# A change to a kernel

A Trainium2 kernel in raw Bass. Each change is traced through the code before it is run; then its result is given, and at the end why.

## The inputs

From the reference program:

~~~python
kernel_name = 'mk_gnn_preln_d2_gnn_r64_d02b62'
~~~

The reference program's inputs, by name, type and shape:

~~~text
x: float32 [50000, 128]
src: int32 [25000]
dst: int32 [25000]
edge_attr_128: float32 [25000, 128]
L0_gnn_W_pre: float32 [128, 256]
L0_gnn_b_pre: float32 [128]
L0_gnn_W_post: float32 [128, 1664]
L0_gnn_b_post: float32 [128]
L0_gnn_W_lin: float32 [128, 128]
L0_gnn_b_lin: float32 [128]
L1_gnn_W1: float32 [256, 256]
L1_gnn_b1: float32 [256]
L1_gnn_W2: float32 [256, 128]
L1_gnn_b2: float32 [128]
~~~

## The kernel

This version passes the check below. Parts that the changes do not touch are left out, as marked.

~~~python
import math
import concourse.bass as bass
from concourse import mybir
ALU = mybir.AluOpType
ACT = mybir.ActivationFunctionType
F32 = mybir.dt.float32
BF16 = mybir.dt.bfloat16
F32R = mybir.dt.float32r
I32 = mybir.dt.int32
P = 128
TILES = 4
CHUNK = P * TILES
LN_EPS = 1e-5
STD_EPS = 1e-5
FAR = 1 << 20
RESET = -3.0e38
AGGS = 4
SCALERS = 3
MX, MN, ME, SD = range(AGGS)
def build(nc, x, src, dst, edge_attr, w_pre, b_pre, w_post, b_post, w_lin, b_lin, w1, b1, w2, b2, out):
    N, F = x.shape
    E = src.shape[0]
    HID = w1.shape[1]
    assert F == P and HID == 2 * P and N >= CHUNK and N < FAR
    NODE_CHUNKS = -(-N // CHUNK)
    EDGE_CHUNKS = -(-E // CHUNK)
    ROWS = 2 * EDGE_CHUNKS
    RW = 2 * P
# ... lines 29 to 33 left out
    keepm_row = nc.dram_tensor("keepm_row", [ROWS * RW], F32, kind="Internal").ap()
    reset_row = nc.dram_tensor("reset_row", [ROWS * RW], BF16, kind="Internal").ap()
    lift_row = nc.dram_tensor("lift_row", [ROWS * RW], BF16, kind="Internal").ap()
    inv_row = nc.dram_tensor("inv_row", [ROWS * RW], F32, kind="Internal").ap()
    table = nc.dram_tensor("table", [N, 2 * P], F32, kind="Internal").ap()
# ... lines 39 to 41 left out
    bank = [nc.alloc_psum_tensor(f"bank{i}", [P, CHUNK], F32) for i in range(8)]
    comb_blocks = [((b - 1) // AGGS, (b - 1) % AGGS,
                    bank[1 + b // 4][:, b % 4 * P:(b % 4 + 1) * P] if b < 12 else bank[0][:, 3 * P:4 * P])
                   for b in range(1, 1 + AGGS * SCALERS)]
    sems = {}
    def sem(name):
        if name not in sems:
            sems[name] = nc.alloc_semaphore(name)
        return sems[name]
    ident = sb("ident", [P, P])
# ... lines 52 to 55 left out
    part_sum = sb("part_sum", [P, SCALERS, P])
    ws_t = sb("ws_t", [P, P])
    wd_t = sb("wd_t", [P, P])
    comb_x = sb("comb_x", [P, P])
    comb_hi = sb("comb_hi", [P, AGGS, SCALERS, P], F32R)
    comb_lo = sb("comb_lo", [P, AGGS, SCALERS, P], F32R)
    comb_sd = sb("comb_sd", [P, SCALERS, P])
    w1_hi = sb("w1_hi", [P, HID], F32R)
    w1_lo = sb("w1_lo", [P, HID], F32R)
    w2_sb = sb("w2_sb", [P, 2, P])
    w1_attr = sb("w1_attr", [P, HID])
# ... lines 67 to 73 left out
    acc_seed = sb("acc_seed", [P, SCALERS * P])
    b_pre_wide = sb("b_pre_wide", [P, P])
    lone_const = sb("lone_const", [P, TILES, P])
    lone_std = sb("lone_std", [P, SCALERS, P])
# ... lines 78 to 80 left out
    dst_i = hd_flat[:, 0:RW + 2].bitcast(I32)
    dst_f = hd_flat[:, RW + 2:2 * RW + 4]
    src_i = hd_flat[:, 2 * RW + 4:3 * RW + 4].bitcast(I32)
    runs = sb("runs", [P, 5, 2, CHUNK])
    work = runs[:, 0:4].rearrange("p q b (n w) -> p (q b n) w", w=RW)
    pos_i = work[:, 15, :].bitcast(I32)
    first = work[:, 0, :]
    final = work[:, 1, :]
    pos1 = work[:, 2, :]
# ... lines 90 to 93 left out
    row_carry = sb("row_carry", [1, P])
    carry_col = sb("carry_col", [P, 1])
    count = work[:, 6, :]
    inv_count = sb("inv_count", [P, RW])
    keepm_sb = sb("keepm_sb", [P, RW])
    keep_sb = sb("keep_sb", [P, RW], BF16)
    reset_sb = sb("reset_sb", [P, RW], BF16)
    lift_sb = sb("lift_sb", [P, RW], BF16)
    far_sb = work[:, 7, :]
    far_diff = work[:, 8, :]
    far_pick = work[:, 9, :]
    to_turn = work[:, 10:15, :]
    index = sb("index", [P, 3, ROWS, 2], I32)
    scale = sb("scale", [P, 3, ROWS, 2])
# ... lines 108 to 128 left out
    nx = sb("nx", [P, 4, TILES, P])
    xdc = sb("xdc", [P, 2, TILES, P])
    nxc = xdc
# ... lines 132 to 143 left out
    w1_sb = run_attr.rearrange("p b (k h) -> p (b k) h", h=HID)[:, 0:2, :]
# ... lines 145 to 151 left out
    x1 = nx[:, 0:2]
    off2 = nx[:, 2]
# ... lines 154 to 165 left out
    N_LO, N_HI, N_LOOP = -6, NODE_CHUNKS + 3, 6
    N_LOOPS = (NODE_CHUNKS - 7 - N_LOOP) // NU
# ... lines 168 to 170 left out
    def run_passes(eng, node_step, edge_step, first_step=N_LO, edge_loop=True):
        for k in range(first_step, N_LOOP):
            node_step(k, 0)
        with eng.Fori(0, N_LOOPS) as i:
            for u in range(NU):
                node_step(N_LOOP + u, i)
        for k in range(N_LOOP + N_LOOPS * NU, N_HI):
            node_step(k, 0)
            if E_LO <= k - N_HI + 1 < 0:
                edge_step(k - N_HI + 1, 0)
        if not edge_loop:
            for k in range(0, E_HI):
                edge_step(k, 0)
            return
        for k in range(0, E_LOOP):
            edge_step(k, 0)
        with eng.Fori(0, E_LOOPS) as i:
            for u in range(EU):
                edge_step(E_LOOP + u, i)
        for k in range(E_LOOP + E_LOOPS * EU, E_HI):
            edge_step(k, 0)
    def node(c):
        return 0 <= c < NODE_CHUNKS
    def edge(c):
        return 0 <= c < EDGE_CHUNKS
    def node_rows(ap, c, i):
        base = min(c * CHUNK, N - CHUNK) + i * (NU * CHUNK)
        return ap[bass.ds(base, CHUNK), :].rearrange("(p j) f -> p j f", j=TILES)
# ... lines 199 to 204 stand in the diff
            sp.dma_start(dst_i[0:1, 1:RW + 2], bass.AP(tensor=d, offset=0, ap=[[RW + 1, 1], [1, RW + 1]])).then_inc(e, 16)
            sp.dma_start(dst_i[1:FULL_ROWS, :],
                         bass.AP(tensor=d, offset=RW - 1, ap=[[RW, FULL_ROWS - 1], [1, RW + 2]])).then_inc(e, 16)
            sp.dma_start(dst_i[FULL_ROWS:ROWS, 0:REST + 1],
                         bass.AP(tensor=d, offset=FULL_ROWS * RW - 1, ap=[[REST + 1, 1], [1, REST + 1]])).then_inc(e, 16)
# ... lines 210 to 215 stand in the diff
            sp.dma_start(w2_sb[:], w2.rearrange("(k p) h -> p k h", p=P)).then_inc(w, 16)
            for j in range(TILES):
                sp.dma_start(b2_all[:, j, :], b2.rearrange("(a f) -> a f", a=1).to_broadcast([P, P])).then_inc(w, 16)
            r = sem("rows_out")
# ... lines 220 to 227 left out
            def node_step(k, i):
                if k == 0:
                    sp.wait_ge(sem("masks_done"), 1)
                    sp.dma_start(keep_row.rearrange("(r w) -> r w", w=RW), keep_sb[0:ROWS, :]).then_inc(r, 16)
                    sp.dma_start(keepm_row.rearrange("(r w) -> r w", w=RW), keepm_sb[0:ROWS, :]).then_inc(r, 16)
                    sp.dma_start(reset_row.rearrange("(r w) -> r w", w=RW), reset_sb[0:ROWS, :]).then_inc(r, 16)
                    sp.dma_start(lift_row.rearrange("(r w) -> r w", w=RW), lift_sb[0:ROWS, :]).then_inc(r, 16)
                    sp.dma_start(inv_row.rearrange("(r w) -> r w", w=RW), inv_count[0:ROWS, :]).then_inc(r, 16)
                first = N_LOOP + N_LOOPS * NU
                if first <= k < first + 4:
                    if k == first:
# ... lines 239 to 245 stand in the diff
                        sp.wait_ge(sem("n_norm1_pool"), c - 3 + NU * i)
                        sp.wait_ge(sem("n_xc"), c - 3 + NU * i)
                    sp.dma_start(nx[:, c % 4], node_rows(x, c, i)).then_inc(sem(f"n_in{c % 4}"), 16)
                c = k
                if node(c):
                    sp.wait_ge(sem("n_norm1"), c + 1 + NU * i)
                    sp.wait_ge(sem("n_norm1_act"), c + 1 + NU * i)
                    sp.wait_ge(sem("n_norm1_pool"), c + 1 + NU * i)
                    sp.wait_ge(sem("n_x1"), c + 1 + NU * i)
                    if c == NODE_CHUNKS - 1:
                        sp.wait_ge(sem(f"n_tabled{(c - 1) % 4}"), 16 * ((c - 1) // 4 + 1))
                    sp.dma_start(node_rows(table, c, i), rows[:, c % 4]).then_inc(sem(f"n_tabled{c % 4}"), 16)
                c = k - 3
                if node(c):
                    sp.wait_ge(sem("n_out"), c + 1 + NU * i)
                    if c == NODE_CHUNKS - 1:
                        sp.wait_ge(sem(f"n_stored{(c - 1) % 2}"), 16 * ((c - 1) // 2 + 1))
                    sp.dma_start(node_rows(out, c, i), nout[:, c % 2]).then_inc(sem(f"n_stored{c % 2}"), 16)
            def edge_step(k, i):
# ... lines 265 to 289 left out
            run_passes(sp, node_step, edge_step)
        @block.gpsimd
        def _(pool):
            fixed = sem("ident_ready")
            pool.memset(ident[:], 0.0).then_inc(sem("ident_zero"), 1)
            pool.iota(pos_i, pattern=[[1, RW]], base=1, channel_multiplier=RW).then_inc(sem("pos_ready"), 1)
# ... lines 296 to 302 stand in the diff
                    pool.wait_ge(sem("n_x1"), c + 1 + NU * i)
                    if c >= 4:
                        pool.wait_ge(sem("n_out"), c - 3 + NU * i)
                    if c == 0:
                        pool.wait_ge(sem("weights_in"), 16 * 7)
                    pool.tensor_tensor(nx1b[:, c % 4], nx1[:, c % 4], b2_all[:], ALU.add).then_inc(sem("n_x1b"), 1)
                c = k + 2
                if node(c):
                    pool.wait_ge(sem(f"n_in{c % 4}"), 16 * (c // 4 + 1) + 16 * i)
                    if c >= 2:
                        pool.wait_ge(sem("n_x1"), c - 1 + NU * i)
                    pool.wait_ge(sem("n_rs1"), c + 1 + NU * i)
# ... lines 315 to 325 stand in the diff
                if c >= 1:
                    pool.wait_ge(sem(f"e_paused{n}"), c)
                pool.memset(pause_go[:, n:n + 1], 0.0).then_inc(sem(f"e_paused{n}"), 1)
            def column(which, c, j):
                return index[:, which, 2 * c + j // 2, j % 2:j % 2 + 1]
            def gather_tile(c, j):
                s = c % 4
                for which, to, of in ((0, hs, table_halves), (1, rows, table)):
                    pool.indirect_dma_start(
                        out=to[:, s, j, :], out_offset=None, in_=of,
# ... lines 336 to 358 left out
            def scatter(c):
# ... lines 360 to 363 left out
                for j in range(TILES):
                    if j == 2:
                        go(5, c, None, 0)
                    pool.indirect_dma_start(
                        out=out, out_offset=bass.IndirectOffsetOnAxis(ap=column(2, c, j), axis=0),
                        in_=eout[:, c % 2, j, :], in_offset=None,
                        bounds_check=N - 1, oob_is_err=False).then_inc(sem(f"e_scattered{c % 4}"), 16)
            def edge_step(k, i):
# ... lines 372 to 375 left out
            run_passes(pool, node_step, edge_step, edge_loop=False)
# ... lines 377 to 379 left out
        def _(pe):
            pe.wait_ge(sem("ident_ready"), 1)
            pe.wait_ge(sem("turn_in"), 16 * 2)
            pe.transpose(bank[0][:, 0:P], w_lin_sb[:], ident[:])
            pe.transpose(bank[0][:, P:2 * P], w_pre_sb[:, 0:P], ident[:])
            pe.transpose(bank[0][:, 2 * P:3 * P], w_pre_sb[:, P:2 * P], ident[:]).then_inc(sem("weights_turned"), 1)
# ... lines 386 to 388 left out
            for s, a, block_psum in comb_blocks:
                b = 1 + s * AGGS + a
                mm = pe.matmul(block_psum, w_post_sb[:, b * P:(b + 1) * P], w_lin_t[:], start=True, stop=True)
            mm.then_inc(sem("comb_ready"), 1)
            for s in range(SCALERS):
                for a in (MX, MN, ME):
                    b = 1 + s * AGGS + a
                    mm = pe.matmul(bank[5][:, (1 + s) * P:(2 + s) * P], w_post_sb[:, b * P:(b + 1) * P], w_lin_t[:],
                                   start=(a == MX), stop=(a == ME))
            mm.then_inc(sem("part_sum_psum"), 1)
# ... lines 399 to 422 stand in the diff
                if node(c):
                    pe.wait_ge(sem("n_norm1"), c + 1 + NU * i)
                    pe.wait_ge(sem("n_norm1_act"), c + 1 + NU * i)
# ... lines 426 to 428 left out
                    for j in range(TILES):
                        mm = pe.transpose(bank[0][:, j * P:(j + 1) * P], nh[:, c % 4, j, :], ident[:])
                    mm.then_inc(sem("n_turn1"), 1)
                c = k - 1
                if node(c):
# ... lines 434 to 436 left out
                    for j in range(TILES):
                        mm = pe.transpose(bank[2][:, j * P:(j + 1) * P], nh2[:, c % 2, j, :], ident[:])
                    mm.then_inc(sem("n_turn2"), 1)
                c = k - 3
                if node(c):
# ... lines 442 to 444 left out
                    for j in range(TILES):
                        for m in range(2):
                            mm = pe.matmul(bank[5][:, j * P:(j + 1) * P], nut[:, c % 2, m, j * P:(j + 1) * P], w2_sb[:, m, :],
                                           start=(m == 0), stop=(m == 1))
                    mm.then_inc(sem("n_out_psum"), 1)
                c = k + 1
                if node(c):
# ... lines 452 to 454 left out
                    for j in range(TILES):
                        mm = pe.matmul(bank[1][:, j * P:(j + 1) * P], nht[:, c % 2, j * P:(j + 1) * P], comb_x[:],
                                       start=True, stop=True)
                    mm.then_inc(sem("n_y_psum"), 1)
                c = k - 2
                if node(c):
                    pe.wait_ge(sem("n_h2l"), c + 1 + NU * i)
                    if c == 0:
                        pe.wait_ge(sem("seed_ready"), 2)
                        pe.wait_ge(sem("turned_out"), 4)
                        pe.wait_ge(sem("w1_ready"), 1)
                        pe.wait_ge(sem("weights_in"), 16 * 7)
                    for m in range(2):
# ... lines 468 to 470 left out
                        pe.matmul(bank[6 + m][:], w1_lo[:, cols], nh2t[:, c % 2, :], start=True, stop=False)
                        pe.matmul(bank[6 + m][:], w1_hi[:, cols], nh2t[:, c % 2, :], start=False, stop=False)
                        pe.matmul(bank[6 + m][:], w1_hi[:, cols], nh2l[:, c % 2, :], start=False, stop=True).then_inc(sem("n_u_psum"), 1)
            def layer0(c, j, i):
# ... lines 475 to 477 left out
                for a in (MX, MN, ME, SD):
                    hi, lo = agg_hi[:, c % 2, a, cols], agg_lo[:, c % 2, a, cols]
                    w_hi, w_lo = (w[:, a].rearrange("p s f -> p (s f)") for w in (comb_hi, comb_lo))
                    if j == 0:
                        pe.wait_ge(sem(f"e_hi{a}"), c + 1 + EU * i)
                    pe.matmul(acc[:, 0:SCALERS * P], hi, w_lo, start=False, stop=False, skip_group_check=True)
                    pe.matmul(acc[:, 0:SCALERS * P], hi, w_hi, start=False, stop=False, skip_group_check=True)
                    if j == 0:
                        pe.wait_ge(sem(f"e_lo{a}"), c + 1 + EU * i)
                    mm = pe.matmul(acc[:, 0:SCALERS * P], lo, w_hi, start=False, stop=(a == SD), skip_group_check=True)
                mm.then_inc(sem("e_layer0"), 1)
            def open_sums():
                pe.wait_ge(sem("n_out"), NODE_CHUNKS)
                pe.wait_ge(sem("n_ut"), 2 * NODE_CHUNKS)
                for acc in (bank[5], bank[6]):
                    mm = pe.matmul(acc[:, 0:SCALERS * P], ident[:], comb_sd[:].rearrange("p s f -> p (s f)"),
                                   start=True, stop=True, skip_group_check=True)
                mm.then_inc(sem("e_sums_open"), 1)
            def turn_sender(c, i):
# ... lines 497 to 501 left out
                for j in range(TILES):
                    mm = pe.transpose(bank[0][:, j * P:(j + 1) * P], hs[:, c % 4, j, :], ident[:])
                mm.then_inc(sem("e_turned_s"), 1)
            def turn_receiver(c, i):
# ... lines 506 to 512 left out
                for j in range(TILES):
                    mm = pe.transpose(bank[1][:, j * P:(j + 1) * P], hd[:, c % 4, j, :], ident[:])
                mm.then_inc(sem("e_turned_d"), 1)
            def turn_attr(c, i):
# ... lines 517 to 521 left out
                for j in range(TILES):
                    mm = pe.transpose(bank[2][:, j * P:(j + 1) * P], attr[:, c % 2, j, :], ident[:])
                mm.then_inc(sem("e_turned_attr"), 1)
# ... lines 525 to 534 left out
            def turn_normed(c, i, last):
                pe.wait_ge(sem("e_norm2"), c + 1 + EU * i)
                if last and c >= 1:
                    pe.wait_ge(sem("e_h2l"), c + EU * i)
                if not last:
                    pe.wait_ge(sem("e_hst"), c + 4 + EU * i)
                for j in range(TILES):
                    mm = pe.transpose(bank[0][:, j * P:(j + 1) * P], h2[:, c % 2, j, :], ident[:])
                mm.then_inc(sem("e_turned2"), 1)
            def hidden(m, b, c, i):
# ... lines 545 to 553 left out
                pe.matmul(bank[b][:], w1_attr[:, cols], run_attr[:, c % 2, :], start=True, stop=False)
                pe.matmul(bank[b][:], w1_lo[:, cols], h2t[:, c % 2, :], start=False, stop=False)
                pe.matmul(bank[b][:], w1_hi[:, cols], h2t[:, c % 2, :], start=False, stop=False)
                pe.wait_ge(sem("e_h2l"), c + 1 + EU * i)
                pe.matmul(bank[b][:], w1_hi[:, cols], h2l[:, c % 2, :], start=False,
                          stop=True).then_inc(sem("e_u_psum"), 1)
            def outputs(c, i):
                pe.wait_ge(sem("e_ut"), 2 * (c + 1) + 2 * EU * i)
                pe.wait_ge(sem("e_b2"), c + 1 + EU * i)
                for j in range(TILES):
                    for m in range(2):
                        mm = pe.matmul(bank[7][:, j * P:(j + 1) * P], ut[:, c % 2, m, j * P:(j + 1) * P], w2_sb[:, m, :],
                                       start=False, stop=(m == 1), skip_group_check=True)
                mm.then_inc(sem("e_out_psum"), 1)
            def edge_step(k, i):
# ... lines 569 to 587 left out
                if behind:
                    hidden(0, 7, k - 1, i)
                    hidden(1, 1, k - 1, i)
                if have:
# ... lines 592 to 598 stand in the diff
            act.dma_start(w_lin_sb[:], w_lin).then_inc(t, 16)
            act.dma_start(w_pre_sb[:], w_pre).then_inc(t, 16)
            act.dma_start(w_post_sb, w_post).then_inc(sem("post_in"), 16)
            with nc.allow_non_contiguous_dma(reason="a bias as one value per partition"):
# ... lines 603 to 618 stand in the diff
                    act.wait_ge(sem("n_mv2"), c + 1 + NU * i)
                    if c >= 2:
                        act.wait_ge(sem("n_rs2"), c - 1 + NU * i)
                    act.activation(nsd2[:, c % 2, :], nmv2[:, c % 2, :, 1], ACT.Sqrt, bias=eps_col[:]).then_inc(sem("n_sd2"), 1)
                c = k + 1
                if node(c):
# ... lines 625 to 629 left out
                if node(c):
# ... lines 631 to 635 left out
                if node(c):
# ... lines 637 to 639 left out
                    act.activation(nsd1[:, c % 2, :], nmv1[:, c % 4, :, 1], ACT.Sqrt, bias=eps_col[:]).then_inc(sem("n_sd1"), 1)
                c = k
                if node(c):
# ... lines 643 to 646 left out
                    for j in range(TILES):
                        last = act.activation(nh2[:, b, j, :], nx1[:, c % 4, j, :], ACT.Identity,
                                              scale=nrs2[:, b, j:j + 1], bias=nms2[:, b, j:j + 1])
                    last.then_inc(sem("n_norm2"), 1)
                c = k + 2
                if node(c):
# ... lines 653 to 656 left out
                    act.activation(nh[:, c % 4, 1, :], nx[:, c % 4, 1, :], ACT.Identity,
                                   scale=nrs1[:, c % 4, 1:2], bias=nms1[:, c % 4, :]).then_inc(sem("n_norm1_act"), 1)
                c = k - 2
                if node(c):
                    for m in range(2):
# ... lines 662 to 664 left out
                        act.activation(nut[:, c % 2, m, :], bank[6 + m][:], ACT.Relu, bias=b1_col[:, m:m + 1]).then_inc(sem("n_ut"), 1)
            def squares(c, i):
# ... lines 667 to 670 left out
                else:
                    act.wait_ge(sem("n_xc"), NODE_CHUNKS)
                    act.wait_ge(sem("n_norm1"), NODE_CHUNKS)
                    act.wait_ge(sem("n_norm1_pool"), NODE_CHUNKS)
                for j in range(TILES):
                    last = act.activation(off2[:, j, :], x1[:, b, j, :], ACT.Square, bias=neg2[:, b, j:j + 1],
                                          accum_out=sq2[:, b, j:j + 1])
                last.then_inc(sem("e_sq2"), 1)
            def spread(c, i):
# ... lines 680 to 682 left out
                act.activation(sd2[:, c % 2, :], sq2[:, c % 2, :], ACT.Sqrt, bias=eps_col[:], scale=1.0 / P).then_inc(sem("e_sd2"), 1)
# ... lines 684 to 695 left out
            def normalise(c, i):
# ... lines 697 to 700 left out
                for j in range(TILES):
                    last = act.activation(h2[:, b, j, :], x1[:, b, j, :], ACT.Identity,
                                          scale=rs2[:, b, j:j + 1], bias=ms2[:, b, j:j + 1])
                last.then_inc(sem("e_norm2"), 1)
# ... lines 705 to 714 left out
            def high_part(a, made, rows, c, i):
# ... lines 716 to 718 left out
                act.activation(agg_hi[:, c % 2, a, :], rows, ACT.Copy).then_inc(sem(f"e_hi{a}"), 1)
# ... lines 720 to 724 left out
            def hidden(m, b, c, i):
# ... lines 726 to 728 left out
                act.activation(ut[:, c % 2, m, :], bank[b][:], ACT.Relu, bias=b1_col[:, m:m + 1]).then_inc(sem("e_ut"), 1)
            def seed(c, j, i):
# ... lines 731 to 736 left out
                act.activation(bank[5 + j % 2][:, 0:SCALERS * P], acc_seed[:], ACT.Copy).then_inc(sem("e_seeded"), 1)
            def scale_attr(c, i):
# ... lines 739 to 741 left out
                for j in range(TILES):
                    last = act.activation(attr[:, c % 2, j, :], attr[:, c % 2, j, :], ACT.Copy,
                                          scale=factor[:, c % 4, 2, j:j + 1])
                last.then_inc(sem("e_attr_scaled"), 1)
            def out_bias(c, i):
                act.wait_ge(sem("e_ut"), 2 * c + 1 + 2 * EU * i)
                act.activation(bank[7][:], b2_all[:].rearrange("p j f -> p (j f)"), ACT.Copy).then_inc(sem("e_b2"), 1)
# ... lines 749 to 751 left out
            def deviation(c, i):
                act.wait_ge(sem("e_var_pos"), c + 1 + EU * i)
                act.activation(var[:], var[:], ACT.Sqrt, bias=eps_col[:]).then_inc(sem("e_std"), 1)
            def edge_step(k, i):
# ... lines 756 to 789 left out
                if ahead:
                    deviation(k + 1, i)
                    high_part(SD, "e_std", var[:], k + 1, i)
                if edge(k + 2):
                    message_squared(k + 2, i)
# ... lines 795 to 801 stand in the diff
            done = [0]
            def after(ins):
                ins.then_inc(chain, 1)
                done[0] += 1
                dve.wait_ge(chain, done[0])
            dve.memset(dst_i, FAR)
            dve.memset(src_i, 0).then_inc(sem("pad_written"), 1)
            dve.memset(eps_col[:], LN_EPS).then_inc(sem("eps_ready"), 1)
            log2 = math.log(2.0)
            for s, v in enumerate((1.0, log2, 1.0 / log2)):
                last = dve.memset(lone_std[:, s, :], math.sqrt(STD_EPS) * v)
            last.then_inc(sem("lone_std_ready"), 1)
            R = slice(0, ROWS)
            dve.wait_ge(sem("weights_turned"), 1)
# ... lines 816 to 839 stand in the diff
                    dve.wait_ge(sem(f"n_in{s}"), 16 * (c // 4 + 1) + 16 * i)
                    for j in range(TILES):
                        last = dve.bn_stats(nbn1[:, b, j, :], nx[:, s, j, :])
                    last.then_inc(sem("n_bn1"), 1)
                if node(k):
# ... lines 845 to 848 left out
                    dve.reciprocal(nrs2[:, b, :], nsd2[:, b, :]).then_inc(sem("n_rs2"), 1)
                if node(k + 3):
                    dve.wait_ge(sem("n_bn1"), k + 4 + NU * i)
                if node(k + 2):
                    c = k + 2
                    dve.wait_ge(sem("n_rs1"), c + 1 + NU * i)
                    dve.scalar_tensor_tensor(nms1[:, c % 4, :], nmv1[:, c % 4, 1, 0:1], -1.0, nrs1[:, c % 4, 1:2],
                                             ALU.mult, ALU.mult).then_inc(sem("n_ms1"), 1)
                if node(k + 3):
                    c, b = k + 3, (k + 3) % 2
                    for j in range(TILES):
                        last = dve.bn_aggr(nmv1[:, c % 4, j, :], nbn1[:, b, j, :])
                    last.then_inc(sem("n_mv1"), 1)
                if node(k + 2):
# ... lines 863 to 866 left out
                    dve.tensor_scalar(nh[:, c % 4, 0, :], nx[:, c % 4, 0, :], nmv1[:, c % 4, 0, 0:1], nrs1[:, c % 4, 0:1],
                                      ALU.subtract, ALU.mult).then_inc(sem("n_norm1"), 1)
                if node(k):
                    b = k % 2
                    dve.wait_ge(sem("n_rs2"), k + 1 + NU * i)
                    dve.scalar_tensor_tensor(nms2[:, b, :], nmv2[:, b, :, 0], -1.0, nrs2[:, b, :],
                                             ALU.mult, ALU.mult).then_inc(sem("n_ms2"), 1)
                if node(k - 1):
# ... lines 875 to 878 left out
                    dve.scalar_tensor_tensor(nh2l[:, c % 2, :], bank[2][:], 0.0, nh2t[:, c % 2, :],
                                             ALU.max, ALU.subtract).then_inc(sem("n_h2l"), 1)
                if node(k - 3):
# ... lines 882 to 886 left out
                    dve.tensor_tensor(nout[:, b], bank[5][:].rearrange("p (j f) -> p j f", j=TILES), nx1b[:, c % 4],
                                      ALU.add).then_inc(sem("n_out"), 1)
                if node(k + 1):
                    c, b = k + 1, (k + 1) % 2
                    dve.wait_ge(sem("n_y_psum"), c + 1 + NU * i)
                    dve.wait_ge(sem("n_xc"), c + 1 + NU * i)
# ... lines 893 to 895 left out
                    dve.tensor_tensor(nx1[:, c % 4], bank[1][:].rearrange("p (j f) -> p j f", j=TILES), nxc[:, b],
                                      ALU.add).then_inc(sem("n_x1"), 1)
                    dve.wait_ge(sem("n_x1"), c + 1 + NU * i)
                    for j in range(TILES):
                        last = dve.bn_stats(nbn2[:, b, j, :], nx1[:, c % 4, j, :])
                    last.then_inc(sem("n_bn2"), 1)
                if node(k + 3):
                    c, b = k + 3, (k + 3) % 2
                    dve.wait_ge(sem("n_sd1"), c + 1 + NU * i)
                    dve.reciprocal(nrs1[:, c % 4, :], nsd1[:, b, :]).then_inc(sem("n_rs1"), 1)
                if node(k + 1):
                    c, b = k + 1, (k + 1) % 2
                    dve.wait_ge(sem("n_bn2"), c + 1 + NU * i)
                    dve.memset(stats_go[:], 0.0)
# ... lines 910 to 918 stand in the diff
                                   ALU.max, ALU.max).then_inc(sem("row_carry_ready"), 1)
# ... lines 920 to 934 stand in the diff
            dve.wait_ge(sem("const_ready"), 1)
            dve.wait_ge(sem("const_psum"), 2)
# ... lines 937 to 955 stand in the diff
                    sem("turned_out"), 1)
                dve.tensor_copy(scale[:, 0:3:2, :, h], turned[:, 3 * ROWS:5 * ROWS].rearrange("p (n r) -> p n r", r=ROWS)).then_inc(
                    sem("turned_out"), 1)
            dve.wait_ge(sem("turned_out"), 4)
            dve.reciprocal(scale[:, 1], scale[:, 0]).then_inc(sem("turned_out"), 1)
# ... lines 961 to 968 left out
            def mix_amp(c, j, i):
# ... lines 970 to 974 left out
                dve.scalar_tensor_tensor(part[:, j % 2, :], acc[:, P:2 * P], factor[:, c % 4, 0, j:j + 1],
                                         xd[:, c % 4, j, :], ALU.mult, ALU.add).then_inc(sem("e_part"), 1)
            def mix_att(c, j, i):
                acc = bank[5 + j % 2]
                dve.wait_ge(sem("e_part"), TILES * c + j + 1 + TILES * EU * i)
                dve.scalar_tensor_tensor(part2[:, j % 2, :], acc[:, 2 * P:3 * P], factor[:, c % 4, 1, j:j + 1],
                                         part[:, j % 2, :], ALU.mult, ALU.add).then_inc(sem("e_part2"), 1)
            def mix_plain(c, j, i):
# ... lines 983 to 987 left out
                if j == 0 and c < 2:
                    dve.wait_ge(sem("n_xc"), NODE_CHUNKS)
                    dve.wait_ge(sem("n_norm1_act"), NODE_CHUNKS)
                    dve.wait_ge(sem("n_norm1_pool"), NODE_CHUNKS)
                dve.scalar_tensor_tensor(x1[:, c % 2, j, :], acc[:, 0:P], 1.0, part2[:, j % 2, :], ALU.mult, ALU.add,
                                         accum_out=sum2[:, c % 2, j:j + 1]).then_inc(sem("e_mixed"), 1)
            def low_part(a, rows, c, i):
# ... lines 995 to 997 left out
                dve.tensor_tensor(agg_lo[:, c % 2, a, :], rows, agg_hi[:, c % 2, a, :],
                                  ALU.subtract).then_inc(sem(f"e_lo{a}"), 1)
            def outputs(c, i):
# ... lines 1001 to 1007 left out
                dve.tensor_tensor(eout[:, b], bank[7][:].rearrange("p (j f) -> p j f", j=TILES), x1[:, b],
                                  ALU.add).then_inc(sem("e_out"), 1)
            def factors(c, i):
# ... lines 1011 to 1014 left out
                dve.reciprocal(rs2[:, b, :], sd2[:, b, :]).then_inc(sem("e_rs2"), 1)
                dve.wait_ge(sem("e_rs2"), c + 1 + EU * i)
                dve.scalar_tensor_tensor(ms2[:, b, :], neg2[:, b, :], 1.0, rs2[:, b, :],
                                         ALU.mult, ALU.mult).then_inc(sem("e_ms2"), 1)
            def normed_low(c, i):
# ... lines 1020 to 1022 left out
                dve.scalar_tensor_tensor(h2l[:, c % 2, :], bank[0][:], 0.0, h2t[:, c % 2, :],
                                         ALU.max, ALU.subtract).then_inc(sem("e_h2l"), 1)
            end = slice(CHUNK - 1, CHUNK)
            def scan_attr(c, i):
# ... lines 1027 to 1033 left out
                dve.tensor_tensor_scan(run_attr[:, b, :], keepm[:, s, :], bank[2][:], run_attr[:, 1 - b, end] if c else 0.0,
                                       ALU.mult, ALU.add).then_inc(sem("e_attr_run"), 1)
            def scan_max(c, i):
# ... lines 1037 to 1045 left out
                dve.tensor_tensor_scan(run_max[:, b, :], reset[:, s, :], bank[3 + c % 2][:],
                                       run_max[:, 1 - b, end] if c else 0.0, ALU.add, ALU.max).then_inc(sem("e_max"), 1)
            def scan_min(c, i):
# ... lines 1049 to 1057 left out
                dve.tensor_tensor_scan(run_min[:, b, :], lift[:, s, :], bank[3 + c % 2][:],
                                       run_min[:, 1 - b, end] if c else 0.0, ALU.add, ALU.min).then_inc(sem("e_min"), 1)
            def scan_sum(c, i):
# ... lines 1061 to 1066 left out
                dve.tensor_tensor_scan(run_sum[:, b, :], keep[:, s, :], bank[3 + c % 2][:],
                                       run_sum[:, 1 - b, end] if c else 0.0, ALU.mult, ALU.add).then_inc(sem("e_sum"), 1)
            def scan_squares(c, i):
# ... lines 1070 to 1075 left out
                dve.tensor_tensor_scan(run_sq[:, b, :], keep[:, s, :], bsq[:, b, :],
                                       run_sq[:, 1 - b, end] if c else 0.0, ALU.mult, ALU.add).then_inc(sem("e_sqsum"), 1)
            def message_mean(c, i):
# ... lines 1079 to 1083 left out
                dve.tensor_tensor(mean_b[:], run_sum[:, b, :], inv[:, s, :], ALU.mult).then_inc(sem("e_mean_b"), 1)
            def square_mean(c, i):
                b, s = c % 2, c % 4
                dve.wait_ge(sem("e_sqsum"), c + 1 + EU * i)
                if c >= 1:
                    dve.wait_ge(sem(f"e_hi{SD}"), c + EU * i)
                    dve.wait_ge(sem(f"e_lo{SD}"), c + EU * i)
                dve.tensor_tensor(var[:], run_sq[:, b, :], inv[:, s, :], ALU.mult).then_inc(sem("e_sq_mean"), 1)
            def variance(c, i):
                dve.wait_ge(sem("e_mean_b2"), c + 1 + EU * i)
                dve.wait_ge(sem("e_sq_mean"), c + 1 + EU * i)
                dve.tensor_tensor(var[:], var[:], mean_b2[:], ALU.subtract).then_inc(sem("e_var"), 1)
# ... lines 1096 to 1099 left out
            def negative_mean(c, i):
                b = c % 2
                dve.wait_ge(sem("e_mixed"), TILES * (c + 1) + TILES * EU * i)
                dve.tensor_scalar(neg2[:, b, :], sum2[:, b, :], -1.0 / P, None, ALU.mult).then_inc(sem("e_neg2"), 1)
            def edge_step(k, i):
# ... lines 1105 to 1134 left out
                    low_part(MN, run_min[:, (k + 1) % 2, :], k + 1, i)
                if have:
                    mix(k, 3, i)
                if ahead:
# ... lines 1139 to 1145 stand in the diff
    import numpy as np
    import concourse.bacc as bacc
    from concourse.bass_utils import run_bass_kernel_spmd
    nc = bacc.Bacc("TRN2", target_bir_lowering=False, num_devices=1)
# ... lines 1150 to 1158 left out
~~~

## The check

Each version is built for the chip and then run in the instruction-level simulator with its race detector on. The run must end, and the outputs must be finite and agree with the reference within bounds. A version can fail by a data race, a semaphore race, a deadlock, NaN or inf, wrong values, a read of memory that it has not written, or a refusal by the build. The simulator fills memory that was never written with NaN and refuses most reads of bytes that still belong to an earlier tile. The race detector takes semaphore waits and drains, with what follows from them, as order. Queue order serves between TensorE's matmuls and transposes, except in the row-tile case below; on another engine it does not order a compute instruction's write after an earlier compute instruction's read, whatever the distance. It also counts as data races, when nothing orders them, two engines on one PSUM bank and 32-partition quadrant, reads included; two matmuls from different row tiles of one tiling mode into one bank and quadrant; and two Pool instructions in which different Q7 cores both read or both write the same 16 partitions, the cores being counted from each operand's start partition. A wait on an engine's compute instruction covers its earlier compute instructions. Most reads of SBUF or PSUM bytes last written under another tensor's name are refused, padding included.

## Change 1, to the kernel above

~~~diff
--- before.py
+++ after.py
@@ -199,6 +199,7 @@
     with nc.Block() as block:
         @block.sync
         def _(sp):
+            sp.dma_start(nx[:, 0], node_rows(x, 0, 0)).then_inc(sem("n_in0"), 16)
             sp.wait_ge(sem("pad_written"), 1)
             e = sem("edge_list_in")
             d = dst.tensor
@@ -210,6 +211,7 @@
             sp.dma_start(src_i[0:FULL_ROWS, :], src[0:FULL_ROWS * RW].rearrange("(r w) -> r w", w=RW)).then_inc(e, 16)
             sp.dma_start(src_i[FULL_ROWS:ROWS, 0:REST],
                          src[FULL_ROWS * RW:E].rearrange("(a w) -> a w", a=1)).then_inc(e, 16)
+            sp.dma_start(nx[:, 1], node_rows(x, 1, 0)).then_inc(sem("n_in1"), 16)
             w = sem("weights_in")
             sp.dma_start(w1_sb, w1.rearrange("(k p) h -> p k h", p=P)).then_inc(w, 16)
             sp.dma_start(b_lin_all[:], b_lin.rearrange("(a f) -> a f", a=1).to_broadcast([P, P])).then_inc(w, 16)
@@ -239,7 +241,7 @@
                         sp.wait_ge(r, 80)
                     load_masks(k - first, 0)
                 c = k + 5
-                if node(c):
+                if node(c) and c >= 2:
                     if c >= 4:
                         sp.wait_ge(sem("n_norm1"), c - 3 + NU * i)
                         sp.wait_ge(sem("n_norm1_act"), c - 3 + NU * i)
@@ -296,7 +298,6 @@
             pool.wait_ge(sem("ident_zero"), 1)
             pool.affine_select(out=ident[:], in_=ident[:], compare_op=ALU.not_equal, fill=1.0, base=0,
                                pattern=[[-1, P]], channel_multiplier=1).then_inc(sem("ident_ready"), 1)
-            pool.wait_ge(sem("const_ready"), 2)
             def node_step(k, i):
                 c = k
                 if node(c):
@@ -315,11 +316,15 @@
                     if c >= 4:
                         pool.wait_ge(sem(f"n_tabled{c % 4}"), 16 * (c // 4) + 16 * i)
                         pool.wait_ge(sem("n_turn1"), c - 3 + NU * i)
-                    pool.tensor_tensor(nxc[:, c % 2], nx[:, c % 4], lone_const[:], ALU.add).then_inc(sem("n_xc"), 1)
+                    if c > 0:
+                        pool.tensor_tensor(nxc[:, c % 2], nx[:, c % 4], lone_const[:], ALU.add).then_inc(sem("n_xc"), 1)
                     for j in (2, 3):
                         last = pool.tensor_scalar(nh[:, c % 4, j, :], nx[:, c % 4, j, :], nmv1[:, c % 4, j, 0:1],
                                                   nrs1[:, c % 4, j:j + 1], ALU.subtract, ALU.mult)
                     last.then_inc(sem("n_norm1_pool"), 1)
+                    if c == 0:
+                        pool.wait_ge(sem("const_ready"), 2)
+                        pool.tensor_tensor(nxc[:, c % 2], nx[:, c % 4], lone_const[:], ALU.add).then_inc(sem("n_xc"), 1)
             def go(n, c, name, count):
                 if name:
                     pool.wait_ge(sem(name), count)
@@ -399,24 +404,17 @@
             pe.wait_ge(sem("start_scanned"), 1)
             pe.transpose(bank[7][0:1, 0:ROWS], start_scan[0:ROWS, RW - 1:RW], ident[0:ROWS, 0:ROWS]).then_inc(sem("row_max_psum"), 1)
             pe.wait_ge(sem("b_post_ready"), 1)
+            pe.wait_ge(sem("part_sum_ready"), 1)
             pe.matmul(bank[5][:, 0:P], b_post_wide[:], w_lin_t[:], start=True, stop=True).then_inc(sem("const_psum"), 1)
             pe.wait_ge(sem("row_carry_ready"), 1)
-            pe.transpose(bank[6][0:ROWS, 0:1], row_carry[0:1, 0:ROWS], ident[0:1, 0:1]).then_inc(sem("carry_psum"), 1)
-            pe.wait_ge(sem("part_sum_ready"), 1)
+            pe.transpose(bank[4][0:ROWS, 0:1], row_carry[0:1, 0:ROWS], ident[0:1, 0:1]).then_inc(sem("carry_psum"), 1)
             pe.wait_ge(sem("comb_copied"), 1)
             pe.wait_ge(sem("lone_std_ready"), 1)
-            pe.wait_ge(sem("count_ready"), 1)
             pe.matmul(bank[6][:, P:(1 + SCALERS) * P], b_pre_wide[:], part_sum[:].rearrange("p s f -> p (s f)"),
                       start=True, stop=True)
             for s in range(SCALERS):
                 mm = pe.matmul(bank[6][:, 0:P], lone_std[:, s, :], comb_sd[:, s, :], start=(s == 0), stop=(s == SCALERS - 1))
             mm.then_inc(sem("const_psum"), 1)
-            for n in range(5):
-                pe.wait_ge(sem("to_turn_ready"), n + 1)
-                for h, to in ((0, bank[4]), (1, bank[7])):
-                    mm = pe.transpose(to[:, n * ROWS:(n + 1) * ROWS], to_turn[0:ROWS, n, h * P:(h + 1) * P],
-                                      ident[0:ROWS, 0:ROWS])
-            mm.then_inc(sem("turned"), 1)
             pe.wait_ge(sem("comb_lo_out"), 1)
             def node_step(k, i):
                 c = k + 1
@@ -592,7 +590,14 @@
                     layer0(k, 3, i)
                 if behind:
                     outputs(k - 1, i)
-            run_passes(pe, node_step, edge_step)
+            node_step(-1, 0)
+            for n in range(5):
+                pe.wait_ge(sem("to_turn_ready"), n + 1)
+                for h, to in ((0, bank[4]), (1, bank[7])):
+                    mm = pe.transpose(to[:, n * ROWS:(n + 1) * ROWS], to_turn[0:ROWS, n, h * P:(h + 1) * P],
+                                      ident[0:ROWS, 0:ROWS])
+            mm.then_inc(sem("turned"), 1)
+            run_passes(pe, node_step, edge_step, first_step=0)
         @block.scalar
         def _(act):
             t = sem("turn_in")
@@ -603,16 +608,6 @@
                 act.dma_start(b_post_col[:], b_post.rearrange("(p a) -> p a", a=1)).then_inc(sem("bias_in"), 16)
                 act.dma_start(b_pre_col[:], b_pre.rearrange("(p a) -> p a", a=1)).then_inc(sem("bias_in"), 16)
                 act.dma_start(b1_col[:], b1.rearrange("(k p) -> p k", p=P)).then_inc(sem("bias_in"), 16)
-            act.wait_ge(sem("comb_ready"), 1)
-            act.activation(comb_x[:], bank[1][:, 0:P], ACT.Copy)
-            for s, a, block_psum in comb_blocks:
-                last = act.activation(comb_hi[:, a, s, :], block_psum, ACT.Copy)
-                if a == SD:
-                    last = act.activation(comb_sd[:, s, :], block_psum, ACT.Copy)
-            last.then_inc(sem("comb_copied"), 1)
-            act.wait_ge(sem("count_ready"), 1)
-            act.activation(to_turn[0:ROWS, 3, :], count[0:ROWS, :], ACT.Ln, bias=1.0).then_inc(sem("amp_ready"), 1)
-            act.wait_ge(sem("eps_ready"), 1)
             def node_step(k, i):
                 c = k
                 if node(c):
@@ -795,7 +790,27 @@
                 if ahead:
                     if k >= 0:
                         seed(k + 1, 0, i)
-            run_passes(act, node_step, edge_step)
+            act.wait_ge(sem("eps_ready"), 1)
+            node_step(-3, 0)
+            node_step(-2, 0)
+            act.wait_ge(sem("comb_ready"), 1)
+            act.activation(comb_x[:], bank[1][:, 0:P], ACT.Copy)
+            for s, a, block_psum in comb_blocks:
+                last = act.activation(comb_hi[:, a, s, :], block_psum, ACT.Copy)
+                if a == SD:
+                    last = act.activation(comb_sd[:, s, :], block_psum, ACT.Copy)
+            last.then_inc(sem("comb_copied"), 1)
+            act.wait_ge(sem("part_sum_psum"), 1)
+            act.activation(part_sum[:].rearrange("p s f -> p (s f)"), bank[5][:, P:(1 + SCALERS) * P],
+                           ACT.Copy).then_inc(sem("part_sum_ready"), 1)
+            act.wait_ge(sem("count_ready"), 1)
+            act.activation(to_turn[0:ROWS, 3, :], count[0:ROWS, :], ACT.Ln, bias=1.0).then_inc(sem("amp_ready"), 1)
+            act.wait_ge(sem("weights_in"), 16 * 7)
+            act.activation(w1_attr[:], w1_sb[:, 1, :], ACT.Copy)
+            act.activation(w1_hi[:], w1_sb[:, 0, :], ACT.Copy).then_inc(sem("w1_rounded"), 1)
+            act.wait_ge(sem("const_psum"), 2)
+            act.activation(acc_seed[:], bank[6][:, P:(1 + SCALERS) * P], ACT.Copy).then_inc(sem("seed_ready"), 1)
+            run_passes(act, node_step, edge_step, first_step=-1)
         @block.vector
         def _(dve):
             chain = sem("dve_setup")
@@ -816,24 +831,6 @@
             dve.tensor_copy(w_lin_t[:], bank[0][:, 0:P])
             dve.tensor_copy(wd_t[:], bank[0][:, P:2 * P])
             dve.tensor_copy(ws_t[:], bank[0][:, 2 * P:3 * P]).then_inc(sem("weights_copied"), 1)
-            dve.wait_ge(sem("edge_list_in"), 16 * 5)
-            dve.wait_ge(sem("pos_ready"), 1)
-            dve.tensor_copy(pos1[R], pos_i[R])
-            dve.tensor_scalar(to_turn[R, 0, :], src_i[R], 2.0, None, ALU.mult).then_inc(sem("to_turn_ready"), 1)
-            after(dve.tensor_copy(dst_f[R], dst_i[R]))
-            dve.tensor_scalar(to_turn[R, 1, :], dst_f[R, 1:RW + 1], float(N - 1), None, ALU.min).then_inc(sem("to_turn_ready"), 1)
-            dve.tensor_tensor(first[R], dst_f[R, 1:RW + 1], dst_f[R, 0:RW], ALU.not_equal)
-            after(dve.tensor_tensor(final[R], dst_f[R, 1:RW + 1], dst_f[R, 2:RW + 2], ALU.not_equal))
-            dve.tensor_scalar(keep_sb[R], first[R], -1.0, 1.0, ALU.mult, ALU.add)
-            dve.tensor_scalar(reset_sb[R], first[R], RESET, None, ALU.mult)
-            dve.tensor_scalar(lift_sb[R], first[R], -RESET, None, ALU.mult)
-            after(dve.tensor_tensor(start_mark[R], first[R], pos1[R], ALU.mult))
-            dve.tensor_tensor_scan(start_scan[R], start_mark[R], start_mark[R], 0.0, ALU.max, ALU.max).then_inc(sem("start_scanned"), 1)
-            after(dve.tensor_scalar(far_sb[R], pos1[R], float(FAR), None, ALU.add))
-            after(dve.tensor_tensor(far_diff[R], dst_f[R, 1:RW + 1], far_sb[R], ALU.subtract))
-            after(dve.tensor_tensor(far_pick[R], far_diff[R], final[R], ALU.mult))
-            dve.tensor_tensor(to_turn[R, 2, :], far_pick[R], far_sb[R], ALU.add).then_inc(sem("to_turn_ready"), 1)
-            dve.memset(row_carry[:], 0.0)
             def node_step(k, i):
                 if node(k + 3):
                     c, b, s = k + 3, (k + 3) % 2, (k + 3) % 4
@@ -910,9 +907,26 @@
                     for j in range(TILES):
                         last = dve.bn_aggr(nmv2[:, b, j, :], nbn2[:, b, j, :])
                     last.then_inc(sem("n_mv2"), 1)
-            dve.wait_ge(sem("part_sum_psum"), 1)
-            dve.tensor_copy(part_sum[:].rearrange("p s f -> p (s f)"),
-                            bank[5][:, P:(1 + SCALERS) * P]).then_inc(sem("part_sum_ready"), 1)
+            node_step(-3, 0)
+            node_step(-2, 0)
+            dve.wait_ge(sem("edge_list_in"), 16 * 5)
+            dve.wait_ge(sem("pos_ready"), 1)
+            dve.tensor_copy(pos1[R], pos_i[R])
+            dve.tensor_scalar(to_turn[R, 0, :], src_i[R], 2.0, None, ALU.mult).then_inc(sem("to_turn_ready"), 1)
+            after(dve.tensor_copy(dst_f[R], dst_i[R]))
+            dve.tensor_scalar(to_turn[R, 1, :], dst_f[R, 1:RW + 1], float(N - 1), None, ALU.min).then_inc(sem("to_turn_ready"), 1)
+            dve.tensor_tensor(first[R], dst_f[R, 1:RW + 1], dst_f[R, 0:RW], ALU.not_equal)
+            after(dve.tensor_tensor(final[R], dst_f[R, 1:RW + 1], dst_f[R, 2:RW + 2], ALU.not_equal))
+            dve.tensor_scalar(keep_sb[R], first[R], -1.0, 1.0, ALU.mult, ALU.add)
+            dve.tensor_scalar(reset_sb[R], first[R], RESET, None, ALU.mult)
+            dve.tensor_scalar(lift_sb[R], first[R], -RESET, None, ALU.mult)
+            after(dve.tensor_tensor(start_mark[R], first[R], pos1[R], ALU.mult))
+            dve.tensor_tensor_scan(start_scan[R], start_mark[R], start_mark[R], 0.0, ALU.max, ALU.max).then_inc(sem("start_scanned"), 1)
+            after(dve.tensor_scalar(far_sb[R], pos1[R], float(FAR), None, ALU.add))
+            after(dve.tensor_tensor(far_diff[R], dst_f[R, 1:RW + 1], far_sb[R], ALU.subtract))
+            after(dve.tensor_tensor(far_pick[R], far_diff[R], final[R], ALU.mult))
+            dve.tensor_tensor(to_turn[R, 2, :], far_pick[R], far_sb[R], ALU.add).then_inc(sem("to_turn_ready"), 1)
+            dve.memset(row_carry[:], 0.0)
             dve.wait_ge(sem("row_max_psum"), 1)
             after(dve.tensor_copy(row_max[0:1, R], bank[7][0:1, 0:ROWS]))
             dve.tensor_tensor_scan(row_carry[0:1, 1:ROWS], row_max[0:1, 0:ROWS - 1], row_max[0:1, 0:ROWS - 1], 0.0,
@@ -920,15 +934,14 @@
             dve.wait_ge(sem("bias_in"), 16 * 3)
             dve.tensor_copy(b_pre_wide[:], b_pre_col[:].to_broadcast([P, P]))
             dve.tensor_copy(b_post_wide[:], b_post_col[:].to_broadcast([P, P])).then_inc(sem("b_post_ready"), 1)
+            dve.wait_ge(sem("comb_copied"), 1)
+            for s, a, block_psum in comb_blocks:
+                last = dve.tensor_tensor(comb_lo[:, a, s, :], block_psum, comb_hi[:, a, s, :], ALU.subtract)
+            last.then_inc(sem("comb_lo_out"), 1)
             dve.wait_ge(sem("carry_psum"), 1)
-            after(dve.tensor_copy(carry_col[R], bank[6][0:ROWS, 0:1]))
+            after(dve.tensor_copy(carry_col[R], bank[4][0:ROWS, 0:1]))
             after(dve.tensor_scalar(seg_start[R], start_scan[R], carry_col[R], None, ALU.max))
             dve.scalar_tensor_tensor(count[R], pos1[R], 1.0, seg_start[R], ALU.add, ALU.subtract).then_inc(sem("count_ready"), 1)
-            dve.wait_ge(sem("count_ready"), 1)
-            after(dve.reciprocal(inv_count[R], count[R]))
-            dve.scalar_tensor_tensor(keepm_sb[R], count[R], -1.0, inv_count[R], ALU.add, ALU.mult).then_inc(sem("masks_done"), 1)
-            dve.wait_ge(sem("amp_ready"), 1)
-            dve.tensor_copy(to_turn[R, 4, :], inv_count[R]).then_inc(sem("to_turn_ready"), 2)
             dve.wait_ge(sem("weights_in"), 16 * 7)
             dve.wait_ge(sem("const_psum"), 1)
             dve.tensor_tensor(edge_const[:], bank[5][:, 0:P], b_lin_all[:], ALU.add).then_inc(sem("const_ready"), 1)
@@ -937,19 +950,16 @@
             for j in range(TILES):
                 last = dve.tensor_tensor(lone_const[:, j, :], bank[6][:, 0:P], edge_const[:], ALU.add)
             last.then_inc(sem("const_ready"), 1)
-            node_step(-3, 0)
-            node_step(-2, 0)
-            dve.tensor_copy(acc_seed[:, 0:P], bank[6][:, P:2 * P])
-            dve.tensor_copy(acc_seed[:, P:SCALERS * P], bank[6][:, 2 * P:(1 + SCALERS) * P]).then_inc(sem("seed_ready"), 1)
+            dve.wait_ge(sem("count_ready"), 1)
+            after(dve.reciprocal(inv_count[R], count[R]))
+            dve.scalar_tensor_tensor(keepm_sb[R], count[R], -1.0, inv_count[R], ALU.add, ALU.mult).then_inc(sem("masks_done"), 1)
+            dve.wait_ge(sem("amp_ready"), 1)
+            dve.tensor_copy(to_turn[R, 4, :], inv_count[R]).then_inc(sem("to_turn_ready"), 2)
+            dve.wait_ge(sem("w1_rounded"), 1)
+            dve.tensor_tensor(w1_lo[:], w1_sb[:, 0, :], w1_hi[:], ALU.subtract).then_inc(sem("w1_ready"), 1)
             dve.wait_ge(sem("seed_ready"), 1)
             dve.tensor_tensor(acc_seed[:, 0:P], acc_seed[:, 0:P], bank[6][:, 0:P], ALU.subtract).then_inc(sem("seed_ready"), 1)
-            dve.wait_ge(sem("comb_copied"), 1)
-            for s, a, block_psum in comb_blocks:
-                last = dve.tensor_tensor(comb_lo[:, a, s, :], block_psum, comb_hi[:, a, s, :], ALU.subtract)
-            last.then_inc(sem("comb_lo_out"), 1)
-            dve.tensor_copy(w1_attr[:], w1_sb[:, 1, :])
-            after(dve.tensor_copy(w1_hi[:], w1_sb[:, 0, :]))
-            dve.tensor_tensor(w1_lo[:], w1_sb[:, 0, :], w1_hi[:], ALU.subtract).then_inc(sem("w1_ready"), 1)
+            node_step(-1, 0)
             dve.wait_ge(sem("turned"), 1)
             for h, turned in ((0, bank[4]), (1, bank[7])):
                 dve.tensor_copy(index[:, :, :, h], turned[:, 0:3 * ROWS].rearrange("p (n r) -> p n r", r=ROWS)).then_inc(
@@ -1139,7 +1149,7 @@
                     low_part(SD, var[:], k + 1, i)
                 if have:
                     negative_mean(k, i)
-            run_passes(dve, node_step, edge_step, first_step=-1)
+            run_passes(dve, node_step, edge_step, first_step=0)
 _NAMES = ["x", "src", "dst", "edge_attr_128", "L0_gnn_W_pre", "L0_gnn_b_pre", "L0_gnn_W_post", "L0_gnn_b_post",
           "L0_gnn_W_lin", "L0_gnn_b_lin", "L1_gnn_W1", "L1_gnn_b1", "L1_gnn_W2", "L1_gnn_b2"]
 def kernel(**inputs):
~~~

### Trace

1. Hunks in order.
- SP: the `nx[:, 0]` load (`n_in0`) goes first, the `nx[:, 1]` load (`n_in1`) follows the edge list, and the loop loads only `c >= 2`.
- Pool: the `const_ready >= 2` wait and the chunk-0 `nxc` add move behind the norm ops.
- PE: `part_sum_ready` is awaited before the `bank[5][:, 0:P]` matmul. The carry transpose goes from `bank[6]` to `bank[4]`. The `count_ready` wait is dropped. The `to_turn` transposes (banks 4, 7) move behind `node_step(-1, 0)`, with `first_step=0`.
- ACT: steps -3 and -2 run first. Then come the comb copies, the `part_sum` copy (bank 5), Ln, `w1_attr`/`w1_hi` (new `w1_rounded`) and the `acc_seed` copy (bank 6), with `first_step=-1`.
- DVE: steps -3 and -2 precede the edge setup. `comb_lo` moves earlier, `carry_col` reads bank 4, `lone_const` precedes `inv_count`, step -1 precedes `turned`, and `first_step=0`.

2. SP loads. Chunks 0 and 1 still add 16 once to `n_in0` and `n_in1`. Readers wait `16 * (c // 4 + 1)`, which is 16 at c=0 and 1, and 32 at c=4. The c=4 reload (k=-1) waits `n_xc >= 1`, which covers the moved add. Loop steps have c ≥ 11 and are unaffected.

3. Step coverage. ACT's printed offsets reach k+2, and `nsd1` belongs to k+3 by DVE's `n_sd1` wait, so -3 is its first working step. PE's highest offset is k+1, so -1 is its first. DVE runs -3, -2, -1 and then 0 onward. No step is skipped or doubled, judging by the printed offsets.

4. Can the early steps block?
- DVE(-3): `bn_stats` c=0 needs `n_in0`. `bn_aggr` gives `n_mv1`=1. ACT(-3), after `eps_ready`, gives `n_sd1`=1. The reciprocal gives `n_rs1`=1.
- DVE(-2): `n_in1` comes from SP after `pad_written`, which DVE posts first. It gives `n_ms1`=1 and `n_norm1`=1, then waits `n_sd1 >= 2`.
- ACT(-2) gives `n_sd1`=2 and `n_norm1_act`=1.

None of these needs PE beyond `weights_turned`. ACT's wait lines there are left out.

5. Setup chain.
- DVE `start_scanned` → PE `row_max_psum` → DVE `row_carry_ready`, `b_post_ready`.
- PE then needs `part_sum_ready`. ACT posts it after `comb_ready` and `part_sum_psum`, both earlier on PE.
- PE posts `const_psum`=1, `carry_psum`, `const_psum`=2.
- DVE posts `comb_lo_out`, `count_ready` and `const_ready`=2.
- ACT posts `amp_ready`, `w1_rounded` and `seed_ready`=1.
- PE(-1) needs `comb_lo_out`, `n_norm1`, `n_norm1_act`, the Pool norm and ACT(-1)'s evacuation. ACT(-1) follows `const_psum >= 2`, and needs at most `n_ms1`=2, which DVE(-1) posts near its start.
- DVE(-1) later waits `n_y_psum >= 1` and `n_xc >= 1`. Pool posts `n_xc` after `const_ready`=2, which is already posted. `to_turn_ready` reaches 5 before DVE(-1).

The chain has no cycle.

6. Bank 5. Can PE's `b_post_wide` matmul collide with ACT's `part_sum` read? `pe.wait_ge(sem("part_sum_ready"), 1)` now precedes it. DVE's `edge_const` read waits `const_psum >= 1`, which follows ACT's read through PE.

7. Banks 0 to 3. `comb_blocks` has b=1..3 in bank 1, 4..7 in bank 2, 8..11 in bank 3 and 12 in bank 0. DVE's reads wait `comb_copied`, which covers all of ACT's reads, `comb_x` included. PE(-1) writes banks 0 and 1 after `comb_lo_out`. ACT's first reads follow `comb_ready`, and those matmuls needed `w_lin_t`; that wait is in lines left out.

8. Bank 4. The carry transpose has no earlier printed user. DVE reads it after `carry_psum`. The `to_turn` transposes overwrite `bank[4][:, 0:ROWS]` at n=0 with only `to_turn_ready >= 1`, posted long before. Is the `carry_col` read ordered before that write? `comb_lo_out` is now posted before the read, so it does not cover it. PE(-1) supplies the order. Its `bank[1]` matmul must wait for `nht`, whose producer is left out. DVE's printed node step never writes `nht`, which points to ACT(-1). ACT(-1) follows `act.wait_ge(sem("count_ready"), 1)`, and `count_ready` follows the `carry_col` copy. This closes if ACT is the writer. Bank 7's `row_max` read precedes `row_carry_ready`, which PE awaits.

9. Bank 6, writes. With the carry gone, nothing reads bank 6 before the const matmuls, so dropping `count_ready` on PE exposes nothing there. The later `n_u_psum` matmuls wait `seed_ready >= 2`.

10. Bank 6, readers. Before the change DVE alone read it during setup. Now two engines do.
- ACT: `act.wait_ge(sem("const_psum"), 2)`, then `act.activation(acc_seed[:], bank[6][:, P:(1 + SCALERS) * P], ACT.Copy)`.
- DVE: `dve.wait_ge(sem("const_psum"), 2)`, then four `dve.tensor_tensor(lone_const[:, j, :], bank[6][:, 0:P], edge_const[:], ALU.add)`.

Both span 128 partitions of one bank.

Is ACT's read ordered after DVE's? ACT's waits before the copy are `comb_ready`, `part_sum_psum`, `count_ready`, `weights_in` and `const_psum`. The only DVE post among them is `count_ready`, issued before `edge_const` and `lone_const`. ACT never waits on `const_ready`.

Is DVE's read ordered after ACT's? Before `lone_const` DVE waits `comb_copied`, `carry_psum`, `weights_in`, `const_psum` and `const_ready`. The latest ACT event these carry is `part_sum_ready`, through PE. `amp_ready`, `w1_rounded` and `seed_ready` are awaited only after `lone_const`.

Neither direction is ordered. The Trainium skill, "PSUM — Partial Sum Buffer", states that two engines on one bank and quadrant collide even read against read and at disjoint columns. The check counts this as a data race. The later `acc_seed` subtraction is safe behind `seed_ready >= 1`; the `lone_const` reads are not.

11. Remaining moves.
- `w1_hi` is float32r, and ACT already writes `comb_hi` of that type, SBUF to SBUF being legal for it. `w1_lo` waits `w1_rounded`, which also covers `w1_attr`.
- `w1_sb` aliases `run_attr`, written first in the edge phase on DVE, after that wait.
- `seed_ready` goes to 1 by ACT and to 2 by DVE after its wait, so the order is fixed.
- The Ln write to `to_turn[:, 3]` is covered by `amp_ready` before `to_turn_ready` reaches 5.
- Pool's c=1 add follows the chunk-0 wait in queue order of waits, so `lone_const` is ready.
- `dst_i` lives in `hd_flat`; whether that aliases a buffer written by early node steps is in lines left out, so an aliasing fault there cannot be judged.

12. Weighing. No new operand is illegal and no wait cycle appears. The unordered ACT and DVE reads of `bank[6]` in step 10 rest wholly on printed lines and lack order on every schedule. They rank above the bank 4 question and the unseen aliasing, which are only possible and would mostly be races too. The forecast is a data race on `bank[6]` during setup.

Verdict before the run: it fails with a data race (chance of passing: 5 in 100).

### Result

The version failed with a data race.

~~~text
PsumBankConflict: PSUM bank conflict (core 0): DVE READ(bank6) and the earlier Activation READ(bank6) both use PSUM bank 6, partitions 0-31, and nothing orders them: the earlier instruction is Activation instruction #30 and engine DVE is only synchronized with Activation instructions through #26.
Prior Instruction I-5874 : ACT Activation wait:S[const_psum]>=2 out=[dt.float32@acc_seed_set:[[384, 128], [1, 384]]] in=[dt.float32@bank6_set+128:[[512, 128], [1, 384]], 0, 1, 0] func=ActivationFunctionType.Copy  update:S[seed_ready]++1
Current Instruction I-7453 : DVE TensorTensor wait:S[const_psum]>=2 out=[dt.float32@lone_const_set:[[512, 128], [1, 128]]] in=[dt.float32@bank6_set:[[512, 128], [1, 128]], dt.float32@edge_const_set:[[128, 128], [1, 128]]] op=AluOpType.add 
~~~

## Trying a fix

Step 10 found this fault. The message's Activation instruction #30 is ACT's `acc_seed` copy, the DVE instruction is a `lone_const` add, both behind `const_psum` >= 2 on `bank6`; DVE knows ACT only through #26. Waiting for `const_ready` >= 2 on ACT supplies the missing order.

~~~diff
--- before.py
+++ after.py
@@ -809,5 +809,5 @@
             act.activation(w1_attr[:], w1_sb[:, 1, :], ACT.Copy)
             act.activation(w1_hi[:], w1_sb[:, 0, :], ACT.Copy).then_inc(sem("w1_rounded"), 1)
-            act.wait_ge(sem("const_psum"), 2)
+            act.wait_ge(sem("const_ready"), 2)
             act.activation(acc_seed[:], bank[6][:, P:(1 + SCALERS) * P], ACT.Copy).then_inc(sem("seed_ready"), 1)
             run_passes(act, node_step, edge_step, first_step=-1)
~~~

`const_ready` reaches 2 only at the last `lone_const` add, itself behind `const_psum` >= 2, so ACT's copy follows both DVE's reads and PE's writes. DVE's `acc_seed` subtraction stays behind `seed_ready`. No cycle arises: the adds need only `comb_copied` and `part_sum_ready` from ACT, both posted earlier. What remains is a hidden second fault: the bank 4 overwrite, likely ordered through `nht`, or aliasing with `hd_flat` in left-out lines. A pass is more likely. Chance of passing: 85 in 100.

The patched version passed the check.

The run confirms that the `const_ready` wait closes the race and deadlocks nothing; the patched version was not run on a chip. It cures the fault, giving up only the overlap of ACT's copy with DVE's reads. In place of the patch, a `seed_ready` >= 1 wait on DVE before the `lone_const` adds would also serve; together with it, the two waits would deadlock. "the adds need only `comb_copied` and `part_sum_ready` from ACT" is false: DVE's steps -3 and -2 also wait on `n_sd1`, posted earlier. The forecast's `nht` order is a guess at left-out lines.

## Why change 1 failed

The rule comes from the Trainium skill, "PSUM — Partial Sum Buffer": two engines may not use one bank and 32-partition quadrant at once, reads and disjoint columns included. Before the change DVE alone read `bank[6]` during setup, so no two engines' reads could meet there. A chip could be harmed too: by that page, overlapping reads raise `PSUM_COLLISION` (status 1004) and mostly return wrong data.

The trace in hindsight. Step 10 decided it, naming both instructions and the missing order in each direction.

Step 8's "The carry transpose has no earlier printed user" holds: by step 7's count no block of `comb_blocks` lies in bank 4. Three details are wrong, without effect on the verdict. Step 5 says that ACT(-1) "needs at most `n_ms1`=2", but by step 3's offset its `nsd1` is for chunk 2 and reads `nmv1`, so it also needs `n_mv1`=3, which DVE(-1) posts before its `n_y_psum` wait. Step 10's list of ACT's waits before the copy, with `count_ready` as the only DVE post, leaves out `eps_ready` and the waits inside node steps -3 and -2; the DVE posts among these also come before `lone_const`, so they order nothing. Step 10's list of DVE's waits before `lone_const` leaves out those before `comb_copied` too, `n_sd1` among them; ACT posts `n_sd1` for them before `part_sum_ready`, so the conclusion stands.

Steps 3, 4, 5, 7 and 8 rested partly on left-out lines; step 8 inferred ACT as the writer of `nht`. The patched version keeps the bank 4 code and the early node steps unchanged and passes, so the simulator finds neither the bank 4 race of step 8 nor a fault from the `hd_flat` aliasing of step 11. The trace named no second fault.

To carry over. When a PSUM read moves from one engine to another, list every other engine's access to that bank and quadrant, reads and other columns included, and find a chain of waits that orders the two. Waiting on the same producer semaphore does not order two readers.
